# A change to a kernel

A Trainium2 kernel in raw Bass. Each change is traced through the code before it is run; then its result is given, and at the end why.

## The kernel

This version passes the check below. Parts that the changes do not touch are left out, as marked.

~~~python
from contextlib import ExitStack
from itertools import count
import concourse.bass as bass
from concourse import mybir
F32 = mybir.dt.float32
BF16 = mybir.dt.bfloat16
I32 = mybir.dt.int32
ALU = mybir.AluOpType
ACT = mybir.ActivationFunctionType
AX = mybir.AxisListType
C = 128
IMG, ROWS, COLS = 8, 32, 32
PIX = ROWS * COLS
TOK = IMG * PIX
HALF = PIX // 2
HROWS = ROWS // 2
PAD = ROWS + 2
# ... lines 18 to 24 stand in the diff
class Core:
    def __init__(self, nc, ctx):
        self.nc, self.ctx, self.new_sems = nc, ctx, []
        self.branch = ctx
        self.untouched = [ctx.enter_context(nc.semaphore(f"indirect{n}")) for n in range(INDIRECT)]
        self.x = self.sb(ctx, "x_t", [C, TOK])
        self.ident = self.sb(ctx, "ident", [C, C])
        self.mean_w = self.sb(ctx, "mean_w", [C, C])
        self.bank = [ctx.enter_context(nc.psum_tensor(f"bank{n}", [C, HALF], F32)) for n in range(8)]
        self.norm = Norm(self)
    def sb(self, mem, name, shape, dtype=F32):
        return mem.enter_context(self.nc.sbuf_tensor(name, shape, dtype))
    def sem(self, name):
        s = self.branch.enter_context(self.nc.semaphore(name))
        self.new_sems.append(s)
        return s
    def indirect_sem(self):
        return self.untouched.pop(0)
# ... lines 43 to 56 left out
        self.core, self.base = core, 0
# ... lines 58 to 69 left out
    def tensor(self, pe, i, src):
        n = self.base + 2 * i
        pe.wait_ge(self.s_cent, START + n)
        for h in range(2):
            out = self.mean[h][:, :] if len(src[h].shape) == 2 else self.mean[h][:, :].rearrange("c (b t) -> c b t", b=src[h].shape[1])
            pe.matmul(out, self.core.mean_w[:, :], src[h], start=True, stop=True).then_inc(self.s_mean, 1)
        pe.wait_ge(self.s_log, START + n)
        for h in range(2):
            pe.wait_ge(self.s_sq, START + n + h + 1)
            pe.matmul(self.var[h][:, :], self.core.mean_w[:, :], self.sq[h][:, :], start=True, stop=True).then_inc(self.s_var, 1)
    def scalar(self, act, i, eps):
        n = self.base + 2 * i
        act.wait_ge(self.s_var, START + n)
        for h in range(2):
            act.wait_ge(self.s_cent, START + n + h + 1)
            act.activation(self.sq[h][:, :], self.cent[h][:, :], ACT.Square).then_inc(self.s_sq, 1)
        act.wait_ge(self.s_out, START + n)
        for h in range(2):
            act.wait_ge(self.s_var, START + n + h + 1)
            act.activation(self.rstd[h][:, :], self.var[h][:, :], ACT.Ln, bias=self.eps[eps][:, 0:1]).then_inc(self.s_log, 1)
        for h in range(2):
            act.wait_ge(self.s_log, START + n + h + 1)
            act.activation(self.rstd[h][:, :], self.rstd[h][:, :], ACT.Exp, scale=-0.5).then_inc(self.s_rstd, 1)
    def vector(self, dve, i, src, dst, cols=COLS):
        self.centre(dve, i, src, cols)
        self.finish(dve, i, dst, cols)
    def centre(self, dve, i, src, cols=COLS):
        n = self.base + 2 * i
        dve.wait_ge(self.s_out, START + n)
        for h in range(2):
            dve.wait_ge(self.s_mean, START + n + h + 1)
            as_src = (lambda t: t) if len(src[h].shape) == 2 else (lambda t: t.rearrange("c (r w) -> c r w", w=cols))
            dve.tensor_tensor(as_src(self.cent[h][:, :]), src[h], as_src(self.mean[h][:, :]), ALU.subtract).then_inc(self.s_cent, 1)
    def finish(self, dve, i, dst, cols=COLS):
        n = self.base + 2 * i
        for h in range(2):
            dve.wait_ge(self.s_rstd, START + n + h + 1)
            dve.tensor_tensor(dst[h], image(self.cent[h], cols), image(self.rstd[h], cols), ALU.mult).then_inc(self.s_out, 1)
# ... lines 108 to 111 left out
def ahead(eng, count, first, start, rest):
    start(0)
    with eng.Fori(0, count - 1) as i:
        first(i)
        start(i + 1)
        rest(i)
    first(count - 1)
    rest(count - 1)
def x_halves(core, b):
    return [core.x[:, bass.ds(o, HALF)] for o in halves(b)]
def image(half, cols=COLS):
    return half[:, :].rearrange("c (r w) -> c r w", w=cols)
# ... lines 124 to 132 left out
    rows = x.rearrange("i r w c -> (i r w) c").rearrange("(i j p) c -> i p j c", p=TILE, j=TPI)
# ... lines 134 to 177 left out
    rows = out.rearrange("i r w c -> (i r w) c").rearrange("(i h j p) c -> i h p j c", p=TILE, j=4, h=2)
    with ExitStack() as mem:
        flat = [core.sb(mem, f"flat{h}", [TILE, 4, C]) for h in range(2)]
        s_turn, s_copied = core.sem("store_turned"), core.sem("store_copied")
        s_stored = [core.sem(f"store_done{h}") for h in range(2)]
        stage = [core.sb(mem, f"store_in{h}", [C, HALF]) for h in range(2)]
        s_stage = core.sem("store_staged")
# ... lines 185 to 216 left out
class Sampling:
    G, TAPS, XY = 8, 9, 2
    GC = C // G
    GT = G * TAPS
    CORNERS = 4
    CELL = CORNERS * GC
    CROWS = 3
    CW = COLS + 3
    CH = -(-(ROWS + 2) // CROWS) * CROWS
    BW, BH = CW, CH + 2
    CELLS = CH * CW * G
    TILES = TOK // TILE
    NOFF = GT * XY
    NLOG = NOFF + GT
def deformable_mixer_and_recurrence(core, args):
    S = Sampling
    table = core.nc.dram_tensor("corner_table", (IMG * S.CELLS, S.CELL), F32).ap()
    with ExitStack() as keep:
        index = core.sb(keep, "df_index", [TILE, TPI, IMG, S.GT], I32)
# ... lines 236 to 240 left out
def sample_positions(core, args, mem, table, index, weight):
    nc, norm, X, S = core.nc, core.norm, core.x, Sampling
    G, TAPS, XY, GC, GT, CORNERS, CROWS, CW, CH, BW, BH = S.G, S.TAPS, S.XY, S.GC, S.GT, S.CORNERS, S.CROWS, S.CW, S.CH, S.BW, S.BH
    CELLS, NOFF, NLOG = S.CELLS, S.NOFF, S.NLOG
    table_rows = table.rearrange("(i t p g) d -> i t p (g d)", g=G, p=CROWS * CW, i=IMG)
    sb = lambda name, dims, dt=F32: core.sb(mem, f"df_{name}", dims, dt)
# ... lines 247 to 263 left out
    part = sb("part", [TILE, 3], I32)
# ... lines 265 to 480 left out
        self.core, self.args, self.table, self.index, self.weight = core, args, table, index, weight
        S = Sampling
        sb = lambda name, dims, dt=F32: core.sb(mem, f"first_{name}", dims, dt)
        self.N = S.GT // 2
        self.own = [sb(f"own_index{k}", [TILE, self.N], I32) for k in range(2)]
        self.samples = [sb(f"samples{k}", [TILE, self.N * S.CELL]) for k in range(2)]
        self.summed = sb("summed", [TILE, C])
        self.turned = sb("turned", [C, TILE])
        self.w_out, self.b_out = sb("w_out", [C, C]), sb("b_out", [C, 1])
        self.s_par, self.s_begun, self.s_own, self.s_weighted, self.s_turn, self.s_copy, self.s_out, self.s_end = (
            core.sem(f"first_{n}") for n in ("params", "begun", "own_index", "weighted", "turned", "turned_copied", "out_product", "end"))
        self.s_sum = [core.sem(f"first_summed{k}") for k in range(2)]
# ... lines 493 to 501 left out
        S, FILL = Sampling, 1280
# ... lines 503 to 505 left out
        zeros = self.samples[0][0:PARTS, 0:FILL].rearrange("p (o f) -> p o f", o=1).broadcast_to([PARTS, 4, FILL])
# ... lines 507 to 511 left out
        S, N = Sampling, self.N
# ... lines 513 to 521 left out
    def tensor(self, pe, b):
        pe.wait_ge(self.s_par, START + 32)
        pe.wait_ge(self.s_sum[1], START + b + 1)
        pe.transpose(self.core.bank[2][:, 0:TILE], self.summed[:, :], self.core.ident[:, :]).then_inc(self.s_turn, 1)
        pe.wait_ge(self.s_copy, START + b + 1)
        pe.matmul(self.core.bank[3][:, 0:TILE], self.w_out[:, :], self.turned[:, :], start=True, stop=True).then_inc(self.s_out, 1)
    def scalar(self, act, b):
        act.wait_ge(self.s_turn, START + b + 1)
        act.activation(self.turned[:, :], self.core.bank[2][:, 0:TILE], ACT.Copy).then_inc(self.s_copy, 1)
    def vector(self, dve, b, s_done):
        S, N = Sampling, self.N
# ... lines 533 to 544 left out
        xs = self.core.x[:, bass.ds(b * PIX, TILE)]
# ... lines 546 to 548 left out
    X, norm, S = core.x, core.norm, Sampling
# ... lines 550 to 556 left out
    sb = lambda name, dims, dt=F32: core.sb(mem, f"dg_{name}", dims, dt)
    own = [sb(f"own_index{k}", [TILE, GT], I32) for k in range(2)]
    samples = [sb(f"samples{k}", [TILE, GT * CELL]) for k in range(2)]
    summed = [sb(f"summed{k}", [TILE, C]) for k in range(2)]
# ... lines 561 to 573 left out
    s_sum = [core.sem(f"dg_summed{k}") for k in range(2)]
# ... lines 575 to 578 left out
    tokens = X[:, :].rearrange("c (b j t) -> c b j t", b=IMG, j=TPI)
# ... lines 580 to 636 left out
            def finish(j):
                pe.wait_ge(s_end, START + IMG * j)
                norm.tensor(pe, j, [phase_half(j, h) for h in range(2)])
                for h in range(2):
                    pe.wait_ge(norm.s_out, START + norm.ready(j, h))
                    for g in range(NG):
                        m = NG * h + g
                        pe.wait_ge(s_gx, START + NM * j + max(0, m - 3))
                        pe.matmul(core.bank[4 + m % 4][:, :], wu[:, g, :], v[:, h * HALF:(h + 1) * HALF], start=True, stop=True).then_inc(s_gmm, 1)
                pe.wait_ge(s_gx, START + NM * (j + 1))
                pe.wait_ge(s_carry, START + j)
# ... lines 648 to 661 left out
            def finish(j):
                norm.scalar(act, j, 1e-5)
                for h in range(2):
                    for g, (_, scale) in enumerate(GATES):
                        m = NG * h + g
                        act.wait_ge(s_gmm, START + NM * j + m + 1)
                        act.activation(gx[:, :, g * IMG + 4 * h:g * IMG + 4 * h + 4].rearrange("c t b -> c b t"),
                                       core.bank[4 + m % 4][:, :].rearrange("c (b t) -> c b t", t=TILE), ACT.Identity,
                                       bias=bias[:, g:g + 1], scale=scale).then_inc(s_gx, 1)
# ... lines 671 to 705 left out
            def finish(j):
                if not isinstance(j, int):
                    add_hidden(j - 1)
                dve.wait_ge(s_end, START + IMG * j)
                norm.vector(dve, j, [phase_half(j, h) for h in range(2)], [v3[:, 4 * h:4 * h + 4] for h in range(2)], TILE)
# ... lines 711 to 718 left out
    nc, norm, X = core.nc, core.norm, core.x
# ... lines 720 to 728 left out
        s_zero, s_par, s_beta, s_v2, s_pool, s_acc, s_den, s_log, s_rsqrt, s_end = (
            core.sem(f"dv_{n}") for n in ("zero", "params", "beta", "squares", "pooled", "acc", "den", "log", "rsqrt", "end"))
# ... lines 731 to 780 left out
                def normalise(b):
                    dve.wait_ge(s_end, START + 2 * b)
                    norm.finish(dve, b, [v3[:, 0:HROWS], v3[:, HROWS:ROWS]])
# ... lines 784 to 803 left out
def routed_depth_ffn(core, args):
    nc, norm, X = core.nc, core.norm, core.x
    HID = args["L1_ffn_w1"].shape[1]
# ... lines 807 to 810 left out
        half = lambda b, h: v[:, bass.ds(b * PIX + h * HALF, HALF)]
# ... lines 812 to 819 left out
        before = core.sb(mem, "rd_before", [C, C])
# ... lines 821 to 829 left out
        (s_par, s_const, s_wide, s_wmm, s_weight, s_diag, s_tie, s_ahead, s_rank, s_coef, s_h1, s_hid, s_y, s_ysum, s_end) = (
            core.sem(f"rd_{n}") for n in ("params", "const", "wide", "weight_product", "weight", "weight_col", "ties", "ahead", "rank",
                                          "coef", "hidden_product", "hidden", "y_product", "y_weighted", "end"))
# ... lines 833 to 942 left out
def scan_mixer(core, args):
    nc, norm, X = core.nc, core.norm, core.x
    GROUPS = 4
    GC = COLS // GROUPS
    RL, IL = ROWS + 1, IMG + 1
    PC = ROWS * GC
# ... lines 949 to 951 left out
    with ExitStack() as mem:
# ... lines 953 to 965 left out
        lam_i, feed_i, fwd_i, rev_i = (by_images(f"ss_{n}_i") for n in ("lam", "feed", "fwd", "rev"))
        sig = core.sb(mem, "ss_sigmoid", [C, HALF])
        y = core.sb(mem, "ss_y", [C, PIX])
        y3 = y[:, :].rearrange("c (r w) -> c r w", w=COLS)
        flat = lambda t: t[:, :, :, :].rearrange("c a b l -> c (a b l)")
# ... lines 971 to 977 left out
        with nc.Block() as block:
# ... lines 979 to 991 left out
            def _(pool):
                for t in (inp, *lam, *og, feed, fwd, rev, lam_i, feed_i, fwd_i, rev_i):
                    pool.memset(flat(t), 0.0).then_inc(s_zero, 1)
                for q in range(GROUPS):
                    for d in range(2):
                        n = 2 * q + d
                        pool.wait_ge(s_images, START + n)
                        pool.wait_ge(s_act, START + NW * PAIRS * (q + 1))
# ... lines 1000 to 1011 stand in the diff
                    for p in range(PAIRS):
                        pe.wait_ge(s_act, START + NW * (PAIRS * q + p))
                        pe.wait_ge(s_inp, START + PAIRS * q + p)
                        for w in range(NW):
                            for i in range(2):
                                mm = pe.matmul(core.bank[w][:, i * PC:(i + 1) * PC].rearrange("c (r w) -> c r w", w=GC), wide[:, w, :],
                                               vg[:, 2 * p + i, :, bass.ds(q * GC, GC)], start=True, stop=True)
# ... lines 1019 to 1030 stand in the diff
                act.preload_act_table_set(LOG_EXP)
                with act.Fori(0, IMG) as b:
# ... lines 1033 to 1036 left out
                with act.Fori(0, GROUPS) as q:
                    act.wait_ge(s_group, START + q)
                    for p in range(PAIRS):
                        for w in range(NW):
# ... lines 1041 to 1046 left out
                            dst = (*lam, *og)[w - 1][:, 2 * p:2 * p + 2, :, 0:ROWS]
                            act.activation(dst, core.bank[w][:, :].rearrange("c (i r w) -> c i w r", i=2, w=GC), ACT.Sigmoid, bias=bias[:, w:w + 1]).then_inc(s_act, 1)
                    for d in range(2):
                        act.wait_ge(s_images, START + 2 * q + d)
                        act.wait_ge(s_feed, START + 2 * q + d + 1)
# ... lines 1052 to 1063 stand in the diff
                dve.wait_ge(s_par, START + 16 * NPAR)
                dve.tensor_copy(wide[:, 0, :], w_all[:, 0:C]).then_inc(s_wide, 1)
                for d in range(2):
# ... lines 1067 to 1075 stand in the diff
                        dve.wait_ge(s_act, START + NW * (PAIRS * q + p) + 1)
                        for i in range(2):
                            at = slice(i * PC, (i + 1) * PC)
                            ins = dve.scalar_tensor_tensor(out=inp[:, 2 * p + i, :, 0:ROWS].rearrange("c w r -> c r w"),
# ... lines 1080 to 1084 left out
                    for d in range(2):
# ... lines 1086 to 1090 left out
                        dve.tensor_tensor_scan(flat(fwd), flat(lam[d]), flat(feed), 0.0, ALU.mult, ALU.subtract)
                        dve.tensor_tensor_scan(back(rev), back(lam[d]), back(feed), 0.0, ALU.mult, ALU.subtract).then_inc(s_rows, 1)
                        dve.wait_ge(s_feed_i, START + n + 1)
# ... lines 1094 to 1099 stand in the diff
                        dve.tensor_tensor(state, state, fwd_i[:, :, :, 0:IMG].rearrange("c r w i -> c i w r"), ALU.add).then_inc(s_sum, 1)
                        dve.wait_ge(s_sum, START + n + 1)
                        dve.tensor_tensor(flat(og[d]), flat(og[d]), flat(fwd), ALU.mult).then_inc(s_prod, 1)
                    dve.wait_ge(s_prod, START + 2 * q + 2)
# ... lines 1104 to 1116 stand in the diff
    PAIR = 2
    GROUP = 4
    def __init__(self, core, mem, name, gate_w, gate_b, hid):
        nc, self.core = core.nc, core
# ... lines 1121 to 1132 stand in the diff
        self.v = sb("v", [C, PIX])
        self.rows = sb("rows", [TILE, TOK])
        self.p = sb("probs", [TILE, T * E])
        self.q = sb("scratch", [TILE, T * E])
        self.hot = [sb(f"hot{k}", [TILE, T * E]) for k in range(2)]
        self.both = sb("both", [TILE, T * E], BF16)
        self.order = sb("order", [TILE, E])
        self.top = sb("top", [TILE, T])
# ... lines 1141 to 1151 stand in the diff
        self.ones16 = sb("ones16", [TILE, TILE], BF16)
        self.zero1 = sb("zero", [TILE, 1])
        self.xin = [sb(f"slots_in{k}", [TILE, self.GROUP, C]) for k in range(2)]
        self.yout = [sb(f"slots_out{k}", [TILE, self.GROUP, C]) for k in range(2)]
        self.own = [sb(f"own_index{k}", [TILE, self.GROUP * self.PAIR], I32) for k in range(2)]
        self.gathered = [sb(f"gathered{k}", [TILE, self.GROUP * self.PAIR * C]) for k in range(2)]
        self.xt = [sb(f"slots_t{k}", [C, TILE]) for k in range(2)]
        self.w1 = [sb(f"w1_of_block{k}", [C, hid]) for k in range(2)]
        (self.s_par, self.s_const, self.s_logit, self.s_logits, self.s_turn, self.s_rows, self.s_step, self.s_exp, self.s_both, self.s_count,
         self.s_index, self.s_ids, self.s_fill, self.s_stage, self.s_begun, self.s_own, self.s_t, self.s_xt, self.s_w1, self.s_h, self.s_act,
         self.s_hid, self.s_o, self.s_y) = (
# ... lines 1163 to 1173 stand in the diff
        view = dram.rearrange("(g j p) c -> g p j c", j=self.GROUP, p=TILE)
        return view[g] if isinstance(g, int) else view[bass.ds(g, 1)].rearrange("o p j c -> p (o j) c")
    def load(self, sp):
        sp.dma_start(self.w[:, :], self.gate_w).then_inc(self.s_par, 16)
        sp.dma_start(self.b[:, :], self.gate_b.rearrange("(o e) -> o e", o=1).broadcast_to([TILE, self.E])).then_inc(self.s_par, 16)
# ... lines 1179 to 1192 left out
    def route_tensor(self, pe, b, v):
        pe.wait_ge(self.s_logits, START + b)
        for j in range(TPI):
            mm = pe.matmul(self.core.bank[4][:, j * self.E:(j + 1) * self.E], v[:, j * TILE:(j + 1) * TILE], self.w[:, :], start=True, stop=True)
        mm.then_inc(self.s_logit, 1)
    def route_vector(self, dve, b):
        E = self.E
# ... lines 1200 to 1203 left out
    def rows_tensor(self, pe, b, src):
        for h in range(2):
            pe.wait_ge(self.s_rows, START + 2 * b)
            for j in range(4):
                mm = pe.transpose(self.core.bank[6 + h][:, j * TILE:(j + 1) * TILE], src[:, h * HALF + j * TILE:h * HALF + (j + 1) * TILE], self.core.ident[:, :])
# ... lines 1209 to 1216 left out
    def choose_tensor(self, pe):
# ... lines 1218 to 1220 left out
        N = self.TILES * self.E // HALF
# ... lines 1222 to 1224 left out
    def choose_vector(self, dve):
        E, T, B, s = self.E, self.TILES, self.BLOCKS, self.s_step
# ... lines 1227 to 1265 left out
        dve.tensor_tensor(top, self.share[:, :, 0], self.share[:, :, 1], ALU.add).then_inc(s, 1)
        dve.wait_ge(s, START + next(n))
        dve.reciprocal(top, top).then_inc(s, 1)
        dve.wait_ge(s, START + next(n))
# ... lines 1270 to 1291 stand in the diff
        dve.tensor_reduce(blocks, by_expert(begun), AX.X, ALU.add).then_inc(s, 1)
# ... lines 1293 to 1311 stand in the diff
            dve.wait_ge(s, START + next(n))
# ... lines 1313 to 1321 stand in the diff
        dve.tensor_scalar(self.expert[:, :], self.expert[:, :], float(E - 1), None, ALU.min).then_inc(s, 1)
        dve.wait_ge(s, START + next(n))
        dve.tensor_copy(self.ids[:, 0, 1:B], self.expert[:, 0:B - 1]).then_inc(self.s_ids, 1)
        dve.tensor_copy(self.ids[:, 0, 0:1], self.expert[:, 0:1]).then_inc(self.s_ids, 1)
        dve.tensor_copy(self.ids[:, 1, :], self.expert[:, :]).then_inc(self.s_ids, 1)
        dve.tensor_copy(self.ids[:, 2, 0:B - 1], self.expert[:, 1:B]).then_inc(self.s_ids, 1)
        dve.tensor_copy(self.ids[:, 2, B - 1:B], self.expert[:, B - 1:B]).then_inc(self.s_ids, 1)
    def scatter_scalar(self, act):
        def stage(p, k):
            act.activation(self.yout[k][:, :, :], self.rows[:, bass.ds((2 * p + k) * HALF, HALF)].rearrange("p (j c) -> p j c", c=C), ACT.Copy).then_inc(self.s_stage, 1)
        act.wait_ge(self.s_rows, START + 2 * IMG)
        stage(0, 0)
        stage(0, 1)
        with act.Fori(1, IMG) as p:
            for k in range(2):
                act.wait_ge(self.s_scatter[k], 16 * self.GROUP * self.PAIR * p)
                stage(p, k)
    def scatter_gpsimd(self, pool):
        N = self.GROUP * self.PAIR
        pool.wait_ge(self.s_fill, START + 16 * self.GROUPS)
        pool.wait_ge(self.s_index, START + 1)
        with pool.Fori(0, IMG) as p:
# ... lines 1344 to 1394 stand in the diff
        def turn(n, j, k):
            pe.wait_ge(self.s_xt, START + lag(n))
            pe.transpose(self.core.bank[j % 2][:, 0:TILE], self.xin[k][:, j, :], self.core.ident[:, :]).then_inc(self.s_t, 1)
        def out(n, r, expert):
            pe.wait_ge(self.s_hid, START + n + 1)
            pe.wait_ge(self.s_y, START + lag(n))
# ... lines 1401 to 1407 stand in the diff
                if not is_last(n, BLOCKS):
                    if j + 1 < G:
                        turn(n + 1, j + 1, k)
                    else:
                        pe.wait_ge(self.s_in[1 - k], START + 16 * (half + 1))
# ... lines 1413 to 1421 left out
    def blocks_scalar(self, act, turned, activated, by_expert=False):
        def experts(row, g):
            return self.experts_of(mybir.EngineType.Activation, row, g) if by_expert else [None] * self.GROUP
        if by_expert:
            act.wait_ge(self.s_ids, START + self.NIDS)
        def turn(n, r, expert):
            act.wait_ge(self.s_t, START + n + 1)
# ... lines 1429 to 1435 stand in the diff
                if not is_last(n, self.BLOCKS):
                    turn(n + 1, (j + 1) % 2, after[j])
                act.wait_ge(self.s_h, START + n + 1)
                activated(n, j % 2, own[j])
        self.groups(group)(act)
    def blocks_vector(self, dve, copy_w1, gated, out, by_expert=False):
        G, DVE = self.GROUP, mybir.EngineType.DVE
# ... lines 1443 to 1446 left out
        def leave(n, j, k, expert):
# ... lines 1448 to 1454 stand in the diff
                n = G * g + j
                if not is_last(n, self.BLOCKS):
                    weights(n + 1, (j + 1) % 2, after[j])
                gated(n, j % 2)
                if j == 1:
                    dve.wait_ge(self.s_stored[k], START + 16 * (half - k))
                if j:
                    leave(n - 1, j - 1, k, before[j])
                elif not is_first(n):
                    leave(n - 1, G - 1, 1 - k, before[j])
# ... lines 1465 to 1506 stand in the diff
    return isinstance(n, int) and n == count - 1
def lag(n):
    return max(n - 1, 0) if isinstance(n, int) else n - 1
def experts_ffn(core, args):
    nc, norm, X = core.nc, core.norm, core.x
    E, _, HID = args["L2_ffn_w1"].shape
    K = HID // C
    W = HID * 2
    with ExitStack() as mem:
# ... lines 1516 to 1525 left out
        with nc.Block() as block:
# ... lines 1527 to 1540 left out
            def _(pe):
# ... lines 1542 to 1550 left out
                def first(r):
                    for c in range(2 * K):
                        mm = pe.matmul(pre[r][:, c * TILE:(c + 1) * TILE], ex.w1[r][:, c * C:(c + 1) * C], ex.xt[r][:, :], start=True, stop=True)
                    return mm
                def second(r, expert):
                    for c in range(K):
                        mm = pe.matmul(outs[r][:, 0:C], hid[r][:, c * TILE:(c + 1) * TILE], w3[:, bass.ds(expert * HID + c * C, C)],
# ... lines 1558 to 1577 left out
                def normalise(b):
                    dve.wait_ge(ex.s_turn, START + 2 * b)
                    norm.finish(dve, b, [image(ex.v[:, h * HALF:(h + 1) * HALF]) for h in range(2)])
# ... lines 1581 to 1594 left out
def sign_conv_mixer(core, args):
    nc, norm, X = core.nc, core.norm, core.x
    TAPS = 9
# ... lines 1598 to 1606 left out
        (s_par, s_zero, s_act, s_w, s_tot, s_conv, s_end) = (
            core.sem(f"sc_{n}") for n in ("params", "zero", "signs", "weights", "scale", "convolved", "end"))
# ... lines 1609 to 1665 left out
                def finish(p, k):
                    for h in range(2):
                        xs = X[:, bass.ds(p * (2 * PIX) + (k * PIX + h * HALF), HALF)]
                        dve.wait_ge(s_conv, START + 4 * p + 2 * k + h + 1)
                        dve.tensor_tensor(xs, xs, core.bank[4 + 2 * k + h][:, :], ALU.add).then_inc(s_end, 1)
# ... lines 1671 to 1683 left out
def normed_experts_ffn(core, args):
    nc, norm, X = core.nc, core.norm, core.x
    E, _, HID = args["L3_ffn_W1"].shape
# ... lines 1687 to 1763 left out
                def normalise(b):
                    norm.finish(dve, 2 * b, [image(ex.v[:, h * HALF:(h + 1) * HALF]) for h in range(2)])
                    for h in range(2):
                        dve.wait_ge(norm.s_out, START + norm.ready(2 * b, h))
                    norm.centre(dve, 2 * b + 1, [ex.v[:, h * HALF:(h + 1) * HALF] for h in range(2)])
                    dve.wait_ge(ex.s_turn, START + 2 * b)
                    norm.finish(dve, 2 * b + 1, [image(u[:, h * HALF:(h + 1) * HALF]) for h in range(2)])
# ... lines 1771 to 1783 left out
        core = Core(nc, ctx)
# ... lines 1785 to 1802 left out
~~~

## The check

Each version is built for the chip and then run in the instruction-level simulator with its race detector on. The run must end, and the outputs must be finite and agree with the reference within bounds. A version can fail by a data race, a semaphore race, a deadlock, NaN or inf, wrong values, a read of memory that it has not written, or a refusal by the build. The simulator fills memory that was never written with NaN and refuses most reads of bytes that still belong to an earlier tile. The race detector takes semaphore waits and drains, with what follows from them, as order. Queue order serves between TensorE's matmuls and transposes, except in the row-tile case below; on another engine it does not order a compute instruction's write after an earlier compute instruction's read, whatever the distance. It also counts as data races, when nothing orders them, two engines on one PSUM bank and 32-partition quadrant, reads included; two matmuls from different row tiles of one tiling mode into one bank and quadrant; and two Pool instructions in which different Q7 cores both read or both write the same 16 partitions, the cores being counted from each operand's start partition. A wait on an engine's compute instruction covers its earlier compute instructions. Most reads of SBUF or PSUM bytes last written under another tensor's name are refused, padding included.

## Change 1, to the kernel above

~~~diff
--- before.py
+++ after.py
@@ -18,7 +18,7 @@
 TILE = 128
 TPI = PIX // TILE
 START = 1
-INDIRECT = 18
+INDIRECT = 20
 LOG_EXP = "natural_log_exp_and_others"
 def halves(b):
     return [b * PIX + h * HALF for h in range(2)]
@@ -1000,12 +1000,10 @@
                         pool.tensor_copy(lam_i[:, :, :, 0:IMG], lam[d][:, :, :, 0:ROWS].rearrange("c i w r -> c r w i")).then_inc(s_lam_i, 1)
                         pool.wait_ge(s_rows, START + n + 1)
                         pool.tensor_tensor(flat(fwd), flat(fwd), flat(rev), ALU.add).then_inc(s_rows_sum, 1)
-                        pool.wait_ge(s_images, START + n + 1)
-                        pool.tensor_tensor(flat(fwd_i), flat(fwd_i), flat(rev_i), ALU.add).then_inc(s_images_sum, 1)
             @block.tensor
             def _(pe):
                 with pe.Fori(0, IMG) as b:
-                    norm.tensor(pe, b, [X[:, bass.ds(o, HALF)] for o in halves(b)])
+                    norm.tensor(pe, b, x_halves(core, b))
                 pe.wait_ge(norm.s_out, START + norm.ready(IMG - 1, 1))
                 pe.wait_ge(s_wide, START + NW)
                 with pe.Fori(0, GROUPS) as q:
@@ -1019,12 +1017,12 @@
                             mm.then_inc(s_mm, 1)
                 pe.wait_ge(s_group, START + GROUPS)
                 norm.done()
-                with pe.Fori(0, IMG) as b:
-                    norm.tensor(pe, b, [v[:, bass.ds(o, HALF)] for o in halves(b)])
+                def outputs(b):
                     pe.wait_ge(s_end, START + 2 * b)
                     for h in range(2):
                         pe.wait_ge(s_affine, START + 2 * b + h + 1)
                         pe.matmul(core.bank[4 + h][:, :], out_w[:, :], y[:, h * HALF:(h + 1) * HALF], start=True, stop=True).then_inc(s_omm, 1)
+                ahead(pe, IMG, lambda b: None, lambda b: norm.tensor(pe, b, [v[:, bass.ds(o, HALF)] for o in halves(b)]), outputs)
                 norm.base -= 2 * IMG
             @block.scalar
             def _(act):
@@ -1052,12 +1050,12 @@
                         act.activation(feed_i[:, :, :, 0:IMG], feed[:, :, :, 0:ROWS].rearrange("c i w r -> c r w i"), ACT.Copy).then_inc(s_feed_i, 1)
                 norm.done()
                 act.preload_act_table_set(LOG_EXP)
-                with act.Fori(0, IMG) as b:
-                    norm.scalar(act, b, 1e-5)
+                def affine(b):
                     for h in range(2):
                         half = y[:, h * HALF:(h + 1) * HALF]
                         act.wait_ge(norm.s_out, START + norm.ready(b, h))
                         act.activation(half, half, ACT.Identity, bias=vecs[:, 1:2], scale=vecs[:, 0:1]).then_inc(s_affine, 1)
+                ahead(act, IMG, affine, lambda b: norm.scalar(act, b, 1e-5), lambda b: None)
                 norm.base -= 2 * IMG
             @block.vector
             def _(dve):
@@ -1067,9 +1065,8 @@
                     for w, at in ((LAM + d, 2 * C + d), (OUT + d, C + d)):
                         src = w_all[:, at:at - d + C:2].rearrange("c (n e) -> c n e", e=1).broadcast_to([C, C // 2, 2])
                         dve.tensor_copy(wide[:, w, :].rearrange("c (n e) -> c n e", e=2), src).then_inc(s_wide, 1)
-                with dve.Fori(0, IMG) as b:
-                    norm.vector(dve, b, [X[:, bass.ds(o, HALF)] for o in halves(b)],
-                                [v[:, bass.ds(o, HALF)].rearrange("c (r w) -> c r w", w=COLS) for o in halves(b)])
+                ahead(dve, IMG, lambda b: norm.finish(dve, b, [image(v[:, bass.ds(o, HALF)]) for o in halves(b)]),
+                      lambda b: norm.centre(dve, b, x_halves(core, b)), lambda b: None)
                 dve.wait_ge(s_zero, START + 12)
                 with dve.Fori(0, GROUPS) as q:
                     for p in range(PAIRS):
@@ -1094,6 +1091,8 @@
                         dve.wait_ge(s_lam_i, START + n + 1)
                         dve.tensor_tensor_scan(flat(fwd_i), flat(lam_i), flat(feed_i), 0.0, ALU.mult, ALU.subtract)
                         dve.tensor_tensor_scan(back(rev_i), back(lam_i), back(feed_i), 0.0, ALU.mult, ALU.subtract).then_inc(s_images, 1)
+                        dve.wait_ge(s_images, START + n + 1)
+                        dve.tensor_tensor(flat(fwd_i), flat(fwd_i), flat(rev_i), ALU.add).then_inc(s_images_sum, 1)
                         dve.wait_ge(s_rows_sum, START + n + 1)
                         dve.wait_ge(s_images_sum, START + n + 1)
                         state = fwd[:, :, :, 0:ROWS]
@@ -1104,13 +1103,15 @@
                     dve.tensor_tensor(vg[:, :, :, bass.ds(q * GC, GC)].rearrange("c i r w -> c i w r"), og[0][:, :, :, 0:ROWS], og[1][:, :, :, 0:ROWS], ALU.add).then_inc(s_group, 1)
                 dve.wait_ge(s_group, START + GROUPS)
                 norm.done()
-                with dve.Fori(0, IMG) as b:
+                def normalise(b):
                     dve.wait_ge(s_omm, START + 2 * b)
-                    norm.vector(dve, b, [v[:, bass.ds(o, HALF)] for o in halves(b)], [y3[:, 0:HROWS], y3[:, HROWS:ROWS]])
+                    norm.finish(dve, b, [y3[:, 0:HROWS], y3[:, HROWS:ROWS]])
+                def add_outputs(b):
                     for h in range(2):
                         xs = X[:, bass.ds(b * PIX + h * HALF, HALF)]
                         dve.wait_ge(s_omm, START + 2 * b + h + 1)
                         dve.scalar_tensor_tensor(out=xs, in0=core.bank[4 + h][:, :], scalar=vecs[:, 2:3], in1=xs, op0=ALU.add, op1=ALU.add).then_inc(s_end, 1)
+                ahead(dve, IMG, normalise, lambda b: norm.centre(dve, b, [v[:, bass.ds(o, HALF)] for o in halves(b)]), add_outputs)
                 norm.base -= 2 * IMG
         norm.done(2)
 class Grouped:
@@ -1121,12 +1122,13 @@
         self.E = E = gate_w.shape[1]
         self.gate_w, self.gate_b = gate_w, gate_b
         self.TILES = T = TOK // TILE
-        self.BLOCKS = self.PAIR * T + E
+        self.BLOCKS = self.PAIR * T + 2 * E
         self.GROUPS = self.BLOCKS // self.GROUP
-        assert self.BLOCKS % self.GROUP == 0 and T * E % HALF == 0
+        self.MID = self.GROUPS // 2
+        assert self.BLOCKS % (4 * self.GROUP) == 0 and T * E % HALF == 0
         rows = (self.BLOCKS * TILE, C)
         self.xs = nc.dram_tensor(f"{name}_slot_inputs", rows, F32).ap()
-        self.ys = nc.dram_tensor(f"{name}_slot_outputs", rows, F32).ap()
+        self.ys = [nc.dram_tensor(f"{name}_slot_outputs{z}", (self.BLOCKS // 2 * TILE, C), F32).ap() for z in range(2)]
         sb = lambda n, shape, dtype=F32: core.sb(mem, f"{name}_{n}", shape, dtype)
         self.w = sb("gate_w", [C, E])
         self.b = sb("gate_b", [TILE, E])
@@ -1141,11 +1143,12 @@
         self.share = sb("share", [TILE, T, self.PAIR])
         self.slot = sb("slot", [TILE, T, self.PAIR])
         self.index = sb("index", [TILE, T, self.PAIR], I32)
+        self.index_y = sb("index_y", [TILE, T, self.PAIR], I32)
         self.limit_i = sb("limits_int", [TILE, self.BLOCKS], I32)
         self.limit = sb("limits", [TILE, self.BLOCKS])
         self.past = sb("past", [1, self.BLOCKS * E])
         self.expert = sb("expert", [1, self.BLOCKS])
-        self.small = sb("small", [TILE, 4, E])
+        self.small = sb("small", [TILE, 4, 2 * E])
         self.ids = sb("ids", [1, 3, self.BLOCKS], I32)
         self.tri = sb("before", [TILE, TILE])
         self.tri16 = sb("before16", [TILE, TILE], BF16)
@@ -1163,11 +1166,12 @@
             core.sem(f"{name}_{n}") for n in ("params", "const", "logit_products", "logits", "rows_turned", "rows_ready", "steps", "exp", "both",
                                               "counted", "index", "ids", "filled", "staged", "begun", "own_index", "slots_turned", "slots_t", "block_w1",
                                               "products", "activated", "hidden", "outputs", "outputs_out"))
-        self.s_weighted, self.s_sum, self.s_end = ([core.sem(f"{name}_{n}{k}") for k in range(2)] for n in ("weighted", "summed", "end"))
+        self.s_weighted, self.s_sum, self.s_end = ([[core.sem(f"{name}_{n}{z}{k}") for k in range(2)] for z in range(2)] for n in ("weighted", "summed", "end"))
         self.s_in = [core.sem(f"{name}_slots_in{k}") for k in range(2)]
         self.s_stored = [core.sem(f"{name}_stored{k}") for k in range(2)]
         self.s_scatter = [core.indirect_sem() for k in range(2)]
         self.s_got = [core.indirect_sem() for k in range(2)]
+        self.s_got_first = core.indirect_sem()
     NCONST = 6
     NIDS = 5
     def group_rows(self, dram, g):
@@ -1270,22 +1274,25 @@
         dve.tensor_tensor(self.share[:, :, :], self.share[:, :, :],
                           top.rearrange("p (t k) -> p t k", k=1).broadcast_to([TILE, T, self.PAIR]), ALU.mult).then_inc(s, 1)
         next(n)
-        by_expert = lambda t: t.rearrange("p (e t) -> p e t", t=T)
-        of_experts = lambda t: t.rearrange("p (e t) -> p e t", t=1).broadcast_to([TILE, E, T])
+        TH = T // 2
+        by_expert = lambda t: t.rearrange("p (e t) -> p e t", t=TH)
+        of_experts = lambda t: t.rearrange("p (e t) -> p e t", t=1).broadcast_to([TILE, 2 * E, TH])
         zeros = lambda width: self.zero1[:, 0:1].broadcast_to([TILE, width])
+        part = [slice(z * TH * E, (z + 1) * TH * E) for z in range(2)]
+        def counted(bank, z):
+            n, at = divmod(z * TH * E, HALF)
+            return self.core.bank[bank + n][:, at:at + TH * E]
         tokens, upto, begun = self.q[:, :], self.p[:, :], self.gathered[0][:, 0:T * E]
         number, blocks, ends, shift = (self.small[:, r, :] for r in range(4))
-        BANKS = T * E // HALF
-        TB = T // BANKS
-        for m in range(BANKS):
-            dve.wait_ge(self.s_count, START + 2 * m + 2)
-            dve.tensor_copy(by_expert(tokens)[:, :, m * TB:(m + 1) * TB], self.core.bank[6 + m][:, :].rearrange("p (t e) -> p e t", e=E)).then_inc(s, 1)
+        dve.wait_ge(self.s_count, START + 2 * (T * E // HALF))
+        for z in range(2):
+            dve.tensor_copy(by_expert(tokens[:, part[z]]), counted(6, z).rearrange("p (t e) -> p e t", e=E)).then_inc(s, 1)
             dve.wait_ge(s, START + next(n))
         dve.tensor_tensor_scan(upto, tokens, zeros(T * E), 0.0, ALU.add, ALU.add).then_inc(s, 1)
         dve.tensor_reduce(number, by_expert(tokens), AX.X, ALU.add).then_inc(s, 1)
         next(n)
         dve.wait_ge(s, START + next(n))
-        dve.tensor_tensor(by_expert(begun), of_experts(number), self.limit[:, 0:T].rearrange("p (e t) -> p e t", e=1).broadcast_to([TILE, E, T]), ALU.is_gt).then_inc(s, 1)
+        dve.tensor_tensor(by_expert(begun), of_experts(number), self.limit[:, 0:TH].rearrange("p (e t) -> p e t", e=1).broadcast_to([TILE, 2 * E, TH]), ALU.is_gt).then_inc(s, 1)
         dve.tensor_tensor(tokens, upto, tokens, ALU.subtract).then_inc(s, 1)
         next(n)
         dve.wait_ge(s, START + next(n))
@@ -1293,19 +1300,21 @@
         dve.wait_ge(s, START + next(n))
         dve.tensor_scalar(blocks, blocks, float(TILE), None, ALU.mult).then_inc(s, 1)
         dve.wait_ge(s, START + next(n))
-        dve.tensor_tensor_scan(ends, blocks, zeros(E), 0.0, ALU.add, ALU.add).then_inc(s, 1)
-        dve.wait_ge(s, START + next(n))
+        for z in range(2):
+            own = slice(z * E, (z + 1) * E)
+            dve.tensor_tensor_scan(ends[:, own], blocks[:, own], zeros(E), float(z * (B // 2) * TILE), ALU.add, ALU.add).then_inc(s, 1)
+            dve.wait_ge(s, START + next(n))
         dve.tensor_tensor(shift, ends, blocks, ALU.subtract).then_inc(s, 1)
-        dve.tensor_tensor(number, by_expert(upto)[:, :, T - 1], number, ALU.subtract).then_inc(s, 1)
+        dve.tensor_tensor(number, by_expert(upto)[:, :, TH - 1], number, ALU.subtract).then_inc(s, 1)
         next(n)
         dve.wait_ge(s, START + next(n))
         dve.tensor_tensor(shift, shift, number, ALU.subtract).then_inc(s, 1)
         dve.wait_ge(s, START + next(n))
         dve.tensor_tensor(by_expert(tokens), by_expert(tokens), of_experts(shift), ALU.add).then_inc(s, 1)
         dve.wait_ge(s, START + next(n))
-        for m in range(BANKS):
-            dve.tensor_tensor(p[:, m * TB:(m + 1) * TB, :], self.core.bank[4 + m][:, :].rearrange("p (t e) -> p t e", e=E),
-                              tokens.rearrange("p (e t) -> p t e", t=T)[:, m * TB:(m + 1) * TB, :], ALU.add).then_inc(s, 1)
+        for z in range(2):
+            dve.tensor_tensor(self.p[:, part[z]].rearrange("p (t e) -> p t e", e=E), counted(4, z).rearrange("p (t e) -> p t e", e=E),
+                              tokens[:, part[z]].rearrange("p (e t) -> p t e", t=TH), ALU.add).then_inc(s, 1)
             dve.wait_ge(s, START + next(n))
         for k in range(self.PAIR):
             dve.tensor_tensor(self.hot[k][:, :], self.hot[k][:, :], self.p[:, :], ALU.mult).then_inc(s, 1)
@@ -1313,9 +1322,16 @@
             dve.tensor_reduce(self.slot[:, :, k], by(self.hot[k]), AX.X, ALU.add).then_inc(s, 1)
             dve.wait_ge(s, START + next(n))
         dve.tensor_copy(self.index[:, :, :], self.slot[:, :, :]).then_inc(self.s_index, 1)
+        dve.wait_ge(self.s_index, START + 1)
+        dve.tensor_scalar(self.slot[:, TH:T, :], self.slot[:, TH:T, :], float(B // 2 * TILE), None, ALU.subtract).then_inc(s, 1)
+        dve.wait_ge(s, START + next(n))
+        dve.tensor_copy(self.index_y[:, :, :], self.slot[:, :, :]).then_inc(self.s_index, 1)
         past = self.past[:, :].rearrange("p (s e) -> p s e", e=E)
-        dve.tensor_tensor(past, ends[0:1].rearrange("p (s e) -> p s e", s=1).broadcast_to([1, B, E]),
-                          self.limit[0:1, :].rearrange("p (s e) -> p s e", e=1).broadcast_to([1, B, E]), ALU.is_le).then_inc(s, 1)
+        for z in range(2):
+            own = slice(z * (B // 2), (z + 1) * (B // 2))
+            dve.tensor_tensor(past[:, own, :], ends[0:1, z * E:(z + 1) * E].rearrange("p (s e) -> p s e", s=1).broadcast_to([1, B // 2, E]),
+                              self.limit[0:1, own].rearrange("p (s e) -> p s e", e=1).broadcast_to([1, B // 2, E]), ALU.is_le).then_inc(s, 1)
+        next(n)
         dve.wait_ge(s, START + next(n))
         dve.tensor_reduce(self.expert[:, :], past, AX.X, ALU.add).then_inc(s, 1)
         dve.wait_ge(s, START + next(n))
@@ -1344,51 +1360,57 @@
             for k in range(2):
                 pool.wait_ge(self.s_stage, START + 2 * p + k + 1)
                 pool.sem_inc(self.s_begun, 1)
-                pool.tensor_copy(self.own[k][:, :], self.indices(2 * p + k)).then_inc(self.s_own, 1)
+                pool.tensor_copy(self.own[k][:, :], self.indices(self.index, 2 * p + k)).then_inc(self.s_own, 1)
                 pool.wait_ge(self.s_own, START + 2 * p + k + 1)
                 pool.sem_inc(self.s_begun, 1)
                 for m in range(N):
                     pool.indirect_dma_start(self.xs[:, :], bass.IndirectOffsetOnAxis(ap=self.own[k][:, m:m + 1], axis=0),
                                             self.yout[k][:, m // self.PAIR, :], None).then_inc(self.s_scatter[k], 16)
-    def indices(self, half):
+    def indices(self, index, half):
         N = self.GROUP * self.PAIR
-        return self.index[:, :, :].rearrange("p t k -> p (t k)")[:, bass.ds(half * N, N)]
+        return index[:, :, :].rearrange("p t k -> p (t k)")[:, bass.ds(half * N, N)]
     def groups(self, group):
-        pairs = (self.GROUPS - 2) // 2
+        pairs = self.MID // 2 - 1
         def run(eng):
-            group(0, 0, 0)
+            group(0, 0, 0, 0)
             with eng.Fori(0, pairs) as p:
-                group(2 * p + 1, 1, p + 1)
-                group(2 * p + 2, 0, p + 1)
-            for g in range(2 * pairs + 1, self.GROUPS):
-                group(g, g % 2, (g + 1) // 2)
+                group(2 * p + 1, 1, p + 1, 0)
+                group(2 * p + 2, 0, p + 1, 0)
+            for g in (self.MID - 1, self.MID):
+                group(g, g % 2, (g + 1) // 2, 0)
+            with eng.Fori(pairs + 1, 2 * pairs + 1) as p:
+                group(2 * p + 1, 1, p + 1, 1)
+                group(2 * p + 2, 0, p + 1, 1)
+            group(self.GROUPS - 1, 1, self.GROUPS // 2, 1)
         return run
     def experts_of(self, engine, row, g):
         _, ids = self.core.nc.values_load_multi_w_load_instructions(
             self.ids[0:1, row, bass.ds(g * self.GROUP, self.GROUP)], [engine], min_val=0, max_val=self.E - 1,
             skip_runtime_bounds_check_because="the ids are counts of experts, and their minimum with the last expert was taken")
         return ids
-    def transfers(self, k):
-        return len(range(k, self.GROUPS, 2))
     def blocks_sync(self, sp):
-        for k in range(2):
-            sp.wait_ge(self.s_scatter[k], 16 * self.GROUP * self.PAIR * IMG)
+        def scattered(images):
+            for k in range(2):
+                sp.wait_ge(self.s_scatter[k], 16 * self.GROUP * self.PAIR * images)
         def load(g, k):
             sp.dma_start(self.xin[k][:, :, :], self.group_rows(self.xs, g)).then_inc(self.s_in[k], 16)
-        def store(g, k):
+        def store(g, k, z):
             sp.wait_ge(self.s_y, START + self.GROUP * (g + 1))
-            sp.dma_start(self.group_rows(self.ys, g), self.yout[k][:, :, :]).then_inc(self.s_stored[k], 16)
+            sp.dma_start(self.group_rows(self.ys[z], g - z * self.MID), self.yout[k][:, :, :]).then_inc(self.s_stored[k], 16)
+        scattered(IMG // 2)
         load(0, 0)
-        def group(g, k, half):
+        def group(g, k, half, z):
             if not is_last(g, self.GROUPS):
                 sp.wait_ge(self.s_t, START + self.GROUP * g)
+                if isinstance(g, int) and g == self.MID - 1:
+                    scattered(IMG)
                 load(g + 1, 1 - k)
             if not is_first(g):
-                store(g - 1, 1 - k)
+                store(g - 1, 1 - k, z)
         self.groups(group)(sp)
-        store(self.GROUPS - 1, (self.GROUPS - 1) % 2)
+        store(self.GROUPS - 1, 1, 1)
         for k in range(2):
-            sp.wait_ge(self.s_stored[k], START + 16 * self.transfers(k))
+            sp.wait_ge(self.s_stored[k], START + 16 * self.MID)
     def blocks_tensor(self, pe, first, second):
         G, BLOCKS, PE = self.GROUP, self.BLOCKS, mybir.EngineType.PE
         pe.wait_ge(self.s_ids, START + self.NIDS)
@@ -1401,7 +1423,7 @@
             second(r, expert).then_inc(self.s_o, 1)
         pe.wait_ge(self.s_in[0], START + 16)
         turn(0, 0, 0)
-        def group(g, k, half):
+        def group(g, k, half, z):
             before = self.experts_of(PE, 0, g)
             for j in range(G):
                 n = G * g + j
@@ -1429,7 +1451,7 @@
             act.wait_ge(self.s_h, START + lag(n))
             turned(r, expert).then_inc(self.s_xt, 1)
         turn(0, 0, experts(1, 0)[0])
-        def group(g, k, half):
+        def group(g, k, half, z):
             after, own = experts(2, g), experts(1, g)
             for j in range(self.GROUP):
                 n = self.GROUP * g + j
@@ -1448,7 +1470,7 @@
             dve.wait_ge(self.s_o, START + n + 1)
             out(j % 2, self.yout[k][:, j, :], expert).then_inc(self.s_y, 1)
         weights(0, 0, self.experts_of(DVE, 1, 0)[0])
-        def group(g, k, half):
+        def group(g, k, half, z):
             after = self.experts_of(DVE, 2, g)
             before = self.experts_of(DVE, 0, g) if by_expert else [None] * G
             for j in range(G):
@@ -1465,42 +1487,66 @@
         self.groups(group)(dve)
         expert = self.experts_of(DVE, 1, self.GROUPS - 1)[G - 1] if by_expert else None
         leave(self.BLOCKS - 1, G - 1, (self.GROUPS - 1) % 2, expert)
+    def first_outputs(self, i):
+        N = self.GROUP * self.PAIR * C
+        return self.rows[:, i * N:(i + 1) * N]
     def combine_gpsimd(self, pool):
+        N = self.GROUP * self.PAIR
+        pool.wait_ge(self.s_index, START + 2)
         for k in range(2):
-            pool.wait_ge(self.s_stored[k], START + 16 * self.transfers(k))
-        with pool.Fori(0, IMG) as p:
+            pool.wait_ge(self.s_stored[k], START + 16 * (self.MID // 2))
+        for i in range(IMG):
+            for m in range(N):
+                t, choice = self.GROUP * i + m // self.PAIR, m % self.PAIR
+                pool.indirect_dma_start(self.first_outputs(i)[:, m * C:(m + 1) * C], None, self.ys[0][:, :],
+                                        bass.IndirectOffsetOnAxis(ap=self.index_y[:, t, choice:choice + 1], axis=0)).then_inc(self.s_got_first, 16)
+        for k in range(2):
+            pool.wait_ge(self.s_stored[k], START + 16 * self.MID)
+        with pool.Fori(0, IMG // 2) as p:
             for k in range(2):
-                pool.wait_ge(self.s_sum[k], START + p)
+                pool.wait_ge(self.s_sum[1][k], START + p)
                 pool.sem_inc(self.s_begun, 1)
-                pool.tensor_copy(self.own[k][:, :], self.indices(2 * p + k)).then_inc(self.s_own, 1)
+                pool.tensor_copy(self.own[k][:, :], self.indices(self.index_y, IMG + 2 * p + k)).then_inc(self.s_own, 1)
                 pool.wait_ge(self.s_own, START + 2 * IMG + 2 * p + k + 1)
                 pool.sem_inc(self.s_begun, 1)
-                for m in range(self.GROUP * self.PAIR):
-                    pool.indirect_dma_start(self.gathered[k][:, m * C:(m + 1) * C], None, self.ys[:, :],
+                for m in range(N):
+                    pool.indirect_dma_start(self.gathered[k][:, m * C:(m + 1) * C], None, self.ys[1][:, :],
                                             bass.IndirectOffsetOnAxis(ap=self.own[k][:, m:m + 1], axis=0)).then_inc(self.s_got[k], 16)
     def combine_tensor(self, pe):
-        with pe.Fori(0, IMG) as p:
+        def add(z, p, k, outputs):
+            pe.wait_ge(self.s_end[z][k], START + p)
+            pe.wait_ge(self.s_weighted[z][k], START + p + 1)
+            for j in range(self.GROUP):
+                for m in range(self.PAIR):
+                    at = (j * self.PAIR + m) * C
+                    mm = pe.matmul(self.core.bank[k][:, j * TILE:(j + 1) * TILE], outputs[:, at:at + C], self.core.ident[:, :],
+                                   start=(m == 0), stop=(m == self.PAIR - 1))
+            mm.then_inc(self.s_sum[z][k], 1)
+        for i in range(IMG):
+            add(0, i // 2, i % 2, self.first_outputs(i))
+        for k in range(2):
+            pe.wait_ge(self.s_end[0][k], START + IMG // 2)
+        with pe.Fori(0, IMG // 2) as p:
             for k in range(2):
-                pe.wait_ge(self.s_end[k], START + p)
-                pe.wait_ge(self.s_weighted[k], START + p + 1)
-                for j in range(self.GROUP):
-                    for m in range(self.PAIR):
-                        at = (j * self.PAIR + m) * C
-                        mm = pe.matmul(self.core.bank[k][:, j * TILE:(j + 1) * TILE], self.gathered[k][:, at:at + C], self.core.ident[:, :],
-                                       start=(m == 0), stop=(m == self.PAIR - 1))
-                mm.then_inc(self.s_sum[k], 1)
+                add(1, p, k, self.gathered[k])
     def combine_vector(self, dve):
         N = self.GROUP * self.PAIR
         share = self.share[:, :, :].rearrange("p t k -> p (t k)")
-        with dve.Fori(0, IMG) as p:
+        def add(z, p, k, outputs):
+            i = z * IMG + 2 * p + k
+            g = outputs.rearrange("p (m c) -> p m c", c=C)
+            w = share[:, bass.ds(i * N, N)].rearrange("p (m c) -> p m c", c=1).broadcast_to([TILE, N, C])
+            dve.tensor_tensor(g, g, w, ALU.mult).then_inc(self.s_weighted[z][k], 1)
+            xs = self.core.x[:, bass.ds(i * HALF, HALF)]
+            dve.wait_ge(self.s_sum[z][k], START + p + 1)
+            dve.tensor_tensor(xs, xs, self.core.bank[k][:, :], ALU.add).then_inc(self.s_end[z][k], 1)
+        for i in range(IMG):
+            dve.wait_ge(self.s_got_first, 16 * N * (i + 1))
+            add(0, i // 2, i % 2, self.first_outputs(i))
+        with dve.Fori(0, IMG // 2) as p:
             for k in range(2):
                 dve.wait_ge(self.s_got[k], 16 * N * (p + 1))
-                g = self.gathered[k][:, :].rearrange("p (m c) -> p m c", c=C)
-                w = share[:, bass.ds((2 * p + k) * N, N)].rearrange("p (m c) -> p m c", c=1).broadcast_to([TILE, N, C])
-                dve.tensor_tensor(g, g, w, ALU.mult).then_inc(self.s_weighted[k], 1)
-                xs = self.core.x[:, bass.ds((2 * p + k) * HALF, HALF)]
-                dve.wait_ge(self.s_sum[k], START + p + 1)
-                dve.tensor_tensor(xs, xs, self.core.bank[k][:, :], ALU.add).then_inc(self.s_end[k], 1)
+                add(1, p, k, self.gathered[k][:, :])
 def is_first(n):
     return isinstance(n, int) and n == 0
 def is_last(n, count):
~~~

### Trace

1. Hunks in diff order.
- `INDIRECT` goes from 18 to 20.
- In `scan_mixer`, the `fwd_i += rev_i` add moves from Pool to DVE. The output norm loops become `ahead` pipelines, touching `s_omm`, `s_affine`, `s_end`, and banks 4 and 5, and so does DVE's first norm loop, over X.
- In `Grouped`, `BLOCKS = PAIR*T + 2*E`, and `MID` is new. `ys` splits into two DRAM tensors, while `xs` stays one. `index_y` is new, and `small` is twice as wide.
- `s_weighted`, `s_sum` and `s_end` become 2x2, and `s_got_first` is new.
- `choose_vector` counts per half of the tokens. `s_index` gets a second increment.
- The `group` functions that `groups` calls get a `z` argument. `blocks_sync` waits for half the scatters first, and for the rest at `MID - 1`.
- `combine_*` gathers the first half into `rows` with `s_got_first`, and the second half into `gathered`.

2. Does the moved add stay ordered? DVE issues both `fwd_i` and `rev_i` scans, with `s_images` on the second. It then waits `s_images, START + n + 1` and adds in place with `s_images_sum`. The wait on the second scan covers the first, since a wait on an engine's compute instruction covers its earlier compute instructions. The later `state` add waits on `s_images_sum`. Pool's remaining `s_images, START + n` before overwriting `lam_i` covers the scans' reads. ACT overwrites `feed_i` under the wait `START + 2*q + d`. The add itself touches neither `lam_i` nor `feed_i`.

3. Does the `ahead` order deadlock in the output loop? DVE issues centre(0), then per trip: wait `s_omm >= START + 2b`, finish(b), centre(b+1), add_outputs(b). Centre(1) needs `s_mean`, which PE issues in `start(1)`, ahead of `outputs(0)`. On PE, norm(1) needs cent(1) and ACT's log(1). ACT issues affine(0), which needs finish(0), and then norm(1). For b=0: finish(0), affine(0), centre(1), norm(1) on PE and ACT, outputs(0), add_outputs(0). No cycle appears. At b=7 the trailing `first` and `rest` run without a new start. For `y`, finish(b+1) waits for the products of b, which follow affine(b). This closes.

4. Do the `choose_vector` counts agree? Take E=8 and T=64 (E is not printed; the old assertion makes it a multiple of 8). TH=32, `TH*E`=256, and `counted(6,1)` gives bank 6, columns 256:512. With E=16 it gives bank 7, column 0. The two `past` operations have two increments, then `next(n)` and a wait on the next count. `ends` increments and waits once per z. `small[:, r, :]` is 2E wide, which matches `of_experts`. Step counting holds.

5. Capacity and group trips with E=8: BLOCKS=144, GROUPS=36, MID=18, pairs=8. The groups are 0; 1 to 16; 17 and 18; then `Fori(9, 17)` gives 19,20 up to 33,34; then 35. Every group runs once. `store(g-1, z)` at g=18 writes `ys[0]` group 17, and at g=19 writes `ys[1]` group 0. Half the tokens fill at most 64+8=72 blocks, which is B//2. Slots of the second half start at 72*128, and `index_y` subtracts exactly that for t from TH. Indices are right.

6. Does the early start preserve what the old full scatter wait protected? The old SP code waited for `16 * GROUP * PAIR * IMG` on both `s_scatter` before `load(0, 0)`, so every scatter had finished before any block was loaded. The new code waits `scattered(IMG // 2)`, which is 16*8*4=512, then loads. Is that partial wait sound as a count? ACT stages p=4 in slot k only after `s_scatter[k] >= 512`, so no scatter of p=4 can contribute to 512. Sound as a semaphore.

7. But the scatters read `self.yout[k][:, m // PAIR, :]`, and block outputs are written into the same `yout[k]`. Who orders the last scatters before the first output? Follow p=7. ACT waits `s_scatter[k] >= 16*8*7 = 896`, which covers p=6, stages p=7 into `yout[k]`, and then leaves `scatter_scalar`. Pool waits `s_stage`, copies `own`, and issues eight DMAs reading `yout[k]`, completing at 1024.

8. On the DVE side, at n=1 in group 0, `leave(0, 0, 0, ...)` runs `dve.wait_ge(self.s_o, START + 1)` and then `out(0, self.yout[0][:, 0, :], ...)`. The preceding wait at j=1 is `s_stored[0] >= START + 16*(0 - 0)`, already met. `s_o` comes from PE, whose chain goes back to `s_xt`, `s_hid`, the load on `s_in[0]`, and so to 512 on `s_scatter`. ACT's part of the chain shows that stage 7 was issued and that 896 was reached. Nothing in it contains 1024.

9. Could another wait supply 1024 before n=0 leaves? In `blocks_sync`, `scattered(IMG)` stands only at `g == MID - 1`, which is group 17, long after. `s_begun` is incremented by Pool, and no printed line waits on it. Lines 1443 to 1446 of `blocks_vector` are left out, but the printed `leave` waits only on `s_o`. So DVE's write of `yout[0]`, and of `yout[1]` in group 1, is unordered against the p=7 scatter reads. The Trainium skill's DMA page names the completion semaphore as the ordering an author has for DMAs; that semaphore is not consulted here.

10. A second overlap is in `xs`. While SP loads groups 0 to 16, the scatters of p=4 to 7 still write `self.xs[:, :]` by index. The actual rows are disjoint halves by step 5. Whether the detector takes the declared whole tensor or the touched rows is not shown, so this only adds weight.

11. Combine: `rows` is overwritten by the first gathers. ACT's stage reads are covered by Pool's earlier `s_stage` waits. The `rows` width is 8*1024=8192=TOK. `gathered[0]`, which held `begun`, is covered by `s_index >= START + 2`. Banks 0 and 1 are taken by PE after `s_weighted[0][k]`, which DVE issues after its last `leave`, and `s_end[0]` guards reuse.

12. Is `s_got_first` safe? Pool issues 64 gathers back to back, and every one adds 16 to one semaphore. DVE waits `16 * N * (i + 1)`, first 128 of 1024. Nothing holds gather 8 back until the first eight have landed. The Trainium skill's DMA page warns that two DMAs in flight on one semaphore let early engine completions of the later one fill the count. So this is a semaphore race as well, but it is met only after blocks of the first half are stored.

13. Weighing: the `yout` race is met at the first block output, on every schedule as far as order goes. The `s_got_first` ambiguity comes later in the same phase. Pipelining, slot numbers and counts closed. The forecast is a refusal for a data race: DVE writes `yout[0]` while the last image's scatter reads are ordered by nothing, with the shared gather semaphore as the next candidate.

Verdict before the run: it fails with a data race (chance of passing: 10 in 100).

### Result

The version failed with a data race.

~~~text
RaceCondition: Single-core race (core 0)
WRITE(ex_slots_out0) without proper synchronization with prior op READ(ex_slots_out0) that updates indirect10 to 928, but this WRITE only waited on indirect10 >= 896. The prior op is SDMA packets on SWDGE queue 0 (qPoolDynamic) engines 0,1,2,3,4,5,6,7,8,9,10,11,12,13,14,15 (#4721 on engine 0).
Prior Instruction I-6332 :  PL DMACopy out=[dt.float32@ex_slot_inputs_set:[[128, 20480], [1, 128]]] in=[dt.float32@ex_slots_out0_set:[[512, 128], [1, 128]], dt.int32@ex_own_index0_set+1:[[8, 128], [1, 1]], R[Pool_last_index_6330]] queue=qPoolDynamic mode=Copy oob_is_err=True cce_op=AluOpType.bypass single_packet=False ant_dge_precooked=False  update:S[indirect10]+=16
Current Instruction I-8505 : DVE TensorCopy wait:S[ex_outputs]>=2 out=[dt.float32@ex_slots_out0_set:[[512, 128], [1, 128]]] in=[dt.float32@bank4_set:[[512, 128], [1, 128]]]  update:S[ex_outputs_out]++1
~~~

## Trying a fix

Steps 7 to 9 found it: DVE's `leave` writes `ex_slots_out0` knowing `indirect10` >= 896, while image 7's second scatter, reading slice 0, ends at 896 + 32 = 928; `yout` needs 1024. Step 12's shared `s_got_first` needs its full count as well.

~~~diff
--- before.py
+++ after.py
@@ -1480,4 +1480,7 @@
                 gated(n, j % 2)
                 if j == 1:
+                    if is_first(g):
+                        for slots in range(2):
+                            dve.wait_ge(self.s_scatter[slots], 16 * G * self.PAIR * IMG)
                     dve.wait_ge(self.s_stored[k], START + 16 * (half - k))
                 if j:
@@ -1541,6 +1544,6 @@
             dve.wait_ge(self.s_sum[z][k], START + p + 1)
             dve.tensor_tensor(xs, xs, self.core.bank[k][:, :], ALU.add).then_inc(self.s_end[z][k], 1)
+        dve.wait_ge(self.s_got_first, 16 * N * IMG)
         for i in range(IMG):
-            dve.wait_ge(self.s_got_first, 16 * N * (i + 1))
             add(0, i // 2, i % 2, self.first_outputs(i))
         with dve.Fori(0, IMG // 2) as p:
~~~

Both `s_scatter` counts reach 16*4*2*8 = 1024 without any block output, so the DVE wait closes no cycle and covers `yout[0]` and `yout[1]`. The loads still start at 512. The 64 first gathers also end at 1024, and one full wait leaves no later increment to confuse it. The `xs` overlap of step 10 drew no message, although load 0 must precede this write. Left-out users of the changed semaphores remain a risk. Chance of passing: 80 in 100.

The patched version passed the check.

The patched version passed; it was not run on a chip. The pass bears out the `yout` cause. DVE now waits for all the scatter reads of both slots before its first output, which cures that race. `yout[1]` is waited for a group earlier than needed. The `s_got_first` hunk was not tested alone, so no run proves its need. The reason for it remains that the later gathers' increments are ordered neither after the partial wait nor after the increments it counts. The hunk gives up adding one image half while later first gathers land. The first loads still start early, but no block output leaves before all the scatters are complete.

## Why change 1 failed

In the kernel before the change, SP waited for all IMG images on both `s_scatter` before `load(0, 0)`, and that protected `yout` as well as `xs`.

The rule, from the message and the DMA page, is that a DMA's completion semaphore, waited for at the full count, orders the DMA, its read of the source included, before a compute engine's write to the same bytes; here nothing else ordered the two. A chip could therefore send overwritten rows (not run).

The trace in hindsight. The forecast was right. Steps 7 to 9 decided it; the message confirms them.

Step 3's "norm(1) needs cent(1) and ACT's log(1)" is false about the log. `pe.wait_ge(self.s_log, START + n)` counts only the logs of the image before, so PE's norm(1) needs log(0), and cent(1) through `s_sq`. ACT's log(1) itself waits on `s_var` from norm(1), so a wait for it would have been a cycle. The step's conclusion, no deadlock, stands.

Step 5 used the E=8 taken in step 4, with "BLOCKS=144, GROUPS=36, MID=18". The message's 20480 rows of `ex_slot_inputs` are 160 blocks, so E = 16, GROUPS = 40, MID = 20, pairs = 9. The group order still covers each group once, and step 5's 72 blocks per half become 64 + 16 = 80, still B//2.

Step 9's "which is group 17" is therefore 19. Step 10's "groups 0 to 16" stops one short even for E = 8: loads 0 to `MID - 1` precede the full wait, so 0 to 17 there and 0 to 19 here.

Step 10's `xs` doubt is settled for the checker, since the patched version still lets the first loads run beside those scatters and passes. Step 9 set aside left-out lines of `blocks_vector`; the message shows they added no order.

Step 12's second candidate, the shared `s_got_first`, appears in no message. It was patched before any run reached a verdict on it.

To carry over. When a change lets a consumer start after only part of a set of DMAs, list every buffer that the old full wait protected, including the DMAs' source buffers that later work reuses, and find a completion wait for each one in which the remaining DMAs and the later work share bytes. The loads from `xs` of groups 0 to `MID - 1` need none here, because their rows are disjoint from those of the remaining scatters.
